# First version of a raw-semaphore, five-engine kernel for two residual linear layers: per-batch sign-adjusted weight, per-batch low-rank adapter, float32r hi/lo split matmuls, double-buffered batches

A Trainium2 kernel in raw Bass, reviewed for correctness before it was run.

## The reference

~~~python
import numpy as np
import jax
import jax.numpy as jnp
def _softmax(x, axis=-1):
    return jax.nn.softmax(x, axis=axis)
def _gelu(x):
    return jax.nn.gelu(x, approximate=True)
def _silu(x):
    return jax.nn.silu(x)
def _sigmoid(x):
    return jax.nn.sigmoid(x)
def _layernorm(x, axis=-1, eps=1e-05):
    m = jnp.mean(x, axis=axis, keepdims=True)
    v = jnp.var(x, axis=axis, keepdims=True)
    return (x - m) / jnp.sqrt(v + eps)
def _scatter_add(tgt, idx, src, axis=0):
    return tgt.at[idx].add(src)
def _segment_sum(src, seg, n):
    return jax.ops.segment_sum(src, seg, n)
kernel_name = 'mk_cond_resid_d2_seqx_r4_108ae1'
def setup_inputs(seed: int=0):
    np.random.seed(seed)
    _w = jnp.asarray
    def _rec_inputs():
        import jax
        import jax.numpy as jnp
        _rk = jax.random.key(seed)
        x = 7.22e-05 + 1 * jax.random.normal(jax.random.fold_in(_rk, 1), (8, 256, 1024), jnp.float32)
        _lenS = 256 - jax.random.randint(jax.random.fold_in(_rk, 7), (8,), 0, max(1, 256 // 4) + 1, jnp.int32)
        _lenS2 = 256 - jax.random.randint(jax.random.fold_in(_rk, 8), (8,), 0, max(1, 256 // 4) + 1, jnp.int32)
        condB_coeff = 0.00219231 + 0.0100837 * jax.random.normal(jax.random.fold_in(_rk, 11), (8,), jnp.float32)
        itok_B_6_15 = jax.random.randint(jax.random.fold_in(_rk, 13), (8,), 6, 16, jnp.int32)
        _validS = jnp.arange(256)[None, :] < _lenS[:, None]
        _validS2 = jnp.arange(256)[None, :] < _lenS2[:, None]
        _causal = jnp.tril(jnp.ones((256, 256), dtype=bool))
        mask_Bx4096x4096_ik1 = jnp.where(jnp.ones((8, 1024, 1024), dtype=bool), 1, 0).astype(jnp.int32)
        return (x, condB_coeff, itok_B_6_15, mask_Bx4096x4096_ik1)
    x, condB_coeff, itok_B_6_15, mask_Bx4096x4096_ik1 = _rec_inputs()
    def _L0_cond_setup():
        import jax, jax.numpy as jnp
        import numpy as np
        B, S, D_IN, D_OUT = (4, 128, 1024, 1024)
        key = jax.random.key(seed)
        k1, k2, k3, k4, k5 = jax.random.split(key, 5)
        hidden_states = jax.random.normal(k1, (B, S, D_IN), dtype=jnp.float32)
        W = jax.random.normal(k2, (D_OUT, D_IN), dtype=jnp.float32) * 0.02
        b = jax.random.normal(k3, (D_OUT,), dtype=jnp.float32) * 0.02
        coeff = jax.random.normal(k4, (B,), dtype=jnp.float32) * 0.01
        mask = jax.random.randint(k5, (B, D_IN, D_OUT), 0, 2, dtype=jnp.int32)
        return {'hidden_states': hidden_states, 'W': W, 'b': b, 'coeff': coeff, 'mask': mask}
    _L0_cond_all = _L0_cond_setup()
    _L0_cond_in = {k: v for k, v in _L0_cond_all.items() if k in ('W', 'b')}
    del _L0_cond_all
    def _L1_cond_setup():
        import jax, jax.numpy as jnp
        import numpy as np
        B, S, D_IN, D_OUT = (4, 512, 1024, 1024)
        RANK, MAX_LORAS = (16, 32)
        key = jax.random.key(seed)
        ks = jax.random.split(key, 6)
        x = jax.random.normal(ks[0], (B, S, D_IN), dtype=jnp.float32)
        adapter_ids = jax.random.randint(ks[1], (B,), 0, MAX_LORAS)
        base_weight = jax.random.normal(ks[2], (D_OUT, D_IN), dtype=jnp.float32) * D_IN ** (-0.5)
        base_bias = jax.random.normal(ks[3], (D_OUT,), dtype=jnp.float32) * 0.01
        lora_A_w = jax.random.normal(ks[4], (MAX_LORAS, RANK, D_IN), dtype=jnp.float32) * D_IN ** (-0.5)
        lora_B_w = jax.random.normal(ks[5], (MAX_LORAS, D_OUT, RANK), dtype=jnp.float32) * RANK ** (-0.5)
        return {'x': x, 'adapter_ids': adapter_ids, 'base_weight': base_weight, 'base_bias': base_bias, 'lora_A_w': lora_A_w, 'lora_B_w': lora_B_w}
    _L1_cond_all = _L1_cond_setup()
    _L1_cond_in = {k: v for k, v in _L1_cond_all.items() if k in ('base_weight', 'base_bias', 'lora_A_w', 'lora_B_w')}
    del _L1_cond_all
    return {'x': x, 'condB_coeff': condB_coeff, 'itok_B_6_15': itok_B_6_15, 'mask_Bx4096x4096_ik1': mask_Bx4096x4096_ik1, 'L0_cond_W': _L0_cond_in['W'], 'L0_cond_b': _L0_cond_in['b'], 'L1_cond_base_weight': _L1_cond_in['base_weight'], 'L1_cond_base_bias': _L1_cond_in['base_bias'], 'L1_cond_lora_A_w': _L1_cond_in['lora_A_w'], 'L1_cond_lora_B_w': _L1_cond_in['lora_B_w']}
def reference(x, condB_coeff, itok_B_6_15, mask_Bx4096x4096_ik1, L0_cond_W, L0_cond_b, L1_cond_base_weight, L1_cond_base_bias, L1_cond_lora_A_w, L1_cond_lora_B_w):
    import jax
    import jax.numpy as jnp
    def _L0_cond_ref(hidden_states, W, b, coeff, mask):
        import jax, jax.numpy as jnp
        import numpy as np
        B, S, D_IN, D_OUT = (4, 128, 1024, 1024)
        output = jnp.einsum('bsi,oi->bso', hidden_states, W) + b
        sign = (2 * mask - 1).astype(hidden_states.dtype)
        diff = jnp.einsum('bsi,bio->bso', hidden_states, sign)
        return output + diff * coeff[:, None, None]
    def _L1_cond_ref(x, adapter_ids, base_weight, base_bias, lora_A_w, lora_B_w):
        import jax, jax.numpy as jnp
        import numpy as np
        B, S, D_IN, D_OUT = (4, 512, 1024, 1024)
        RANK, MAX_LORAS = (16, 32)
        result = jnp.einsum('bsd,od->bso', x, base_weight) + base_bias
        A = lora_A_w[adapter_ids]
        Bw = lora_B_w[adapter_ids]
        h = jnp.einsum('bsd,brd->bsr', x, A)
        lora_out = jnp.einsum('bsr,bor->bso', h, Bw)
        result = result + lora_out
        return result.astype(x.dtype)
    x = x + _L0_cond_ref(x, L0_cond_W, L0_cond_b, condB_coeff, mask_Bx4096x4096_ik1)
    x = x + _L1_cond_ref(x, itok_B_6_15, L1_cond_base_weight, L1_cond_base_bias, L1_cond_lora_A_w, L1_cond_lora_B_w)
    return x
_drawn_inputs = setup_inputs
def setup_inputs(seed=0):
    import zlib
    import numpy as np
    out = dict(_drawn_inputs(seed))
    spreads = {}
    factors = {'L0_cond_b': 3.499, 'L1_cond_base_bias': 8.0}
    for name, (base, spread) in spreads.items():
        noise = np.random.default_rng([zlib.crc32(name.encode()), seed]).standard_normal(out[name].shape)
        drawn = base * np.exp(spread * noise) if base else spread * noise
        out[name] = jnp.asarray(drawn.astype(out[name].dtype))
    for name, factor in factors.items():
        out[name] = (out[name] * factor).astype(out[name].dtype)
    return out
~~~

## The kernel

A first version; none has passed the check yet.

The kernel computes y = x + x·(W0ᵀ + coeff·sign(mask)) + b0 and then z = y + y·W1ᵀ + b1 + adapter(y) for eight batches. Every fp32 operand is split into a float32r high part and low part, so that three fast matmuls give nearly fp32 precision. A prologue transposes W0 and W1 and sorts the adapters into DRAM scratch. A software pipeline then overlaps the first layer of one batch with the second layer of the previous one, using a five-slot load ring, double-buffered rows and adapters, and hand-counted semaphores.

~~~python
from contextlib import ExitStack
import concourse.bass as bass
from concourse import mybir
F32 = mybir.dt.float32
F32R = mybir.dt.float32r
I32 = mybir.dt.int32
ALU = mybir.AluOpType
ACT = mybir.ActivationFunctionType
AX_X = mybir.AxisListType.X
P = 128
Q = 32
HALF = 512
def two_layer_kernel(nc, x, coeff, ids, mask, W0, b0, W1, b1, lora_a, lora_b, out):
    NB, S, D = x.shape
    NL, R, _ = lora_a.shape
    KT = D // P
    ST = S // P
    OH = D // HALF
    KG = D // HALF
    TG = HALF // P
    SLOTS = 5
    WS = 4
    UB = 3
    assert (NB, S, D, R) == (8, 256, 1024, 16) and NB * R == P
    last = NB - 1
    pieces = [("x", 0)] + [("w0", 0, p) for p in range(4)]
    for j in range(4):
        pieces += [("m", j), ("w0", 1, j)]
    pieces += [("x", 1)]
    for j in range(4):
        pieces += [("m", 4 + j), ("w1", 0, j)]
    pieces += [("a",), ("b",), ("b1",)] + [("w1", 1, p) for p in range(4)]
    LEAD = len(pieces)
    batch_pieces = [("x", 0), ("x", 1)] + [("m", k) for k in range(KT)]
    PER = len(batch_pieces)
    assert PER % SLOTS == 0
    WEIGHT = {"x": 64, "m": 16, "w0": 16, "w1": 16, "a": 16 * NB, "b": 16 * NB, "b1": 16}
    place, filled = {}, [0] * SLOTS
    for n, piece in enumerate(pieces):
        filled[n % SLOTS] += WEIGHT[piece[0]]
        place[piece] = (n % SLOTS, filled[n % SLOTS])
    def slot_of(j):
        return (LEAD + j) % SLOTS
    gain = [sum(WEIGHT[batch_pieces[j][0]] for j in range(PER) if slot_of(j) == s) for s in range(SLOTS)]
    def landed_at(b, piece):
        if isinstance(b, int) and b == 0:
            return place[piece]
        j = batch_pieces.index(piece)
        s = slot_of(j)
        upto = sum(WEIGHT[batch_pieces[i][0]] for i in range(j + 1) if slot_of(i) == s)
        return s, (b - 1) * gain[s] + filled[s] + upto
    units = []
    for p in range(4):
        units += [("w0", 0, p, h) for h in range(2)]
    for j in range(4):
        units += [("w0", 1, j, h) for h in range(2)]
    for j in range(4):
        units += [("w1", 0, j, h) for h in range(2)]
    units += [("a", 0), ("a", 1), ("b", 0), ("b", 1)]
    for p in range(4):
        units += [("w1", 1, p, h) for h in range(2)]
    number = {u: n for n, u in enumerate(units)}
    W0_UNITS = sum(u[0] == "w0" for u in units)
    scratch_a = nc.dram_tensor("adapter_a_parts", [NB, P, KT * 2 * R], F32).ap()
    scratch_b = nc.dram_tensor("adapter_b_parts", [2, P, D], F32).ap()
    with ExitStack() as ctx:
        def sb(name, shape, dt=F32):
            return ctx.enter_context(nc.sbuf_tensor(name, shape, dt))
        def sem(name):
            return ctx.enter_context(nc.semaphore(name))
        load = sb("load", [P, SLOTS, D])
        w0t = sb("w0t", [P, KT, D])
        w1hi = sb("w1hi", [P, KT, D], F32R)
        w1lo = sb("w1lo", [P, KT, D], F32R)
        whi = sb("whi", [P, WS, D], F32R)
        wlo = sb("wlo", [P, WS, D], F32R)
        xt = sb("xt", [P, TG, S])
        xhi = sb("xhi", [P, KT, S], F32R)
        xlo = sb("xlo", [P, KT, S], F32R)
        xy = sb("xy", [P, 2, ST, D])
        yhi = sb("yhi", [P, ST, KT, P], F32R)
        ylo = sb("ylo", [P, ST, KT, P], F32R)
        bias0 = sb("bias0", [P, D])
        bias1lo = sb("bias1lo", [P, D], F32R)
        cs = sb("cs", [P, NB])
        id_row = sb("id_row", [1, NB], I32)
        ident = sb("ident", [P, P])
        at = sb("at", [P, 2, KT, 2 * R], F32R)
        bt = sb("bt", [P, 2, D], F32R)
        hsum = sb("hsum", [P, ST, R])
        ht = sb("ht", [P, S], F32R)
        a_stage = yhi[:, :, :, :].rearrange("p s k m -> p (s k m)").rearrange("p (b k r) -> p b k r", b=NB, k=KT)
        b_stage = ylo[:, :, :, :].rearrange("p s k m -> p (s k m)").rearrange("p (h o) -> p h o", h=2)
        b_sorted_view = xt[:, :, :].rearrange("p t m -> p (t m)")
        ps = ctx.enter_context(nc.psum_tensor("ps", [P, 8, HALF], F32))
        ACC, ZB, TR, SM = 0, 4, 6, 7
        UNIT_BANKS = (ZB, ZB + 1, TR)
        HT0 = 128
        landed = [sem(f"landed{s}") for s in range(SLOTS)]
        ids_in = sem("ids_in")
        coeff_in = sem("coeff_in")
        bias0_in = sem("bias0_in")
        x_in = sem("x_in")
        parts_stored = sem("parts_stored")
        bias1_moved = sem("bias1_moved")
        at_in = sem("at_in")
        bt_in = sem("bt_in")
        z_stored = sem("z_stored")
        ident_set = sem("ident_set")
        zeros_set = sem("zeros_set")
        ones_set = sem("ones_set")
        xb_added = sem("xb_added")
        unit_turned = sem("unit_turned")
        w0_copied = sem("w0_copied")
        parts_hi = sem("parts_hi")
        parts_lo = sem("parts_lo")
        b_sorted = sem("b_sorted")
        bias1_hi = sem("bias1_hi")
        bias1_lo = sem("bias1_lo")
        x_turned = sem("x_turned")
        x_hi = sem("x_hi")
        x_lo = sem("x_lo")
        sign_made = sem("sign_made")
        w_made = sem("w_made")
        w_hi = sem("w_hi")
        w_lo = sem("w_lo")
        w_used = sem("w_used")
        acc_done = sem("acc_done")
        y_made = sem("y_made")
        y_turned = sem("y_turned")
        y_hi = sem("y_hi")
        y_lo = sem("y_lo")
        h_done = sem("h_done")
        h_summed = sem("h_summed")
        h_turned = sem("h_turned")
        h_hi = sem("h_hi")
        h_lo = sem("h_lo")
        z_done = sem("z_done")
        z_made = sem("z_made")
        block = ctx.enter_context(nc.Block())
        def arrived(eng, b, piece):
            s, v = landed_at(b, piece)
            eng.wait_ge(landed[s], v)
            return s
        def split_count(u):
            return u + 1 - min(u + 1, W0_UNITS)
        def split_views(u, part):
            kind = units[u][0]
            bank = ps[:, UNIT_BANKS[u % UB], :]
            if kind == "w1":
                _, g, p, h = units[u]
                k0 = g * TG + 2 * h
                w = (w1hi, w1lo)[part]
                return w[:, k0:k0 + 2, 2 * P * p:2 * P * (p + 1)], bank.rearrange("p (k o) -> p k o", k=2)
            h = units[u][1]
            if kind == "a":
                dst = a_stage[:, :, 4 * h:4 * h + 4, part * R:(part + 1) * R].rearrange("p b k r -> p k b r")
                return dst, bank.rearrange("p (k b r) -> p k b r", k=4, b=NB)
            dst = b_stage[:, part, :].rearrange("p (m o) -> p o m", o=8)[:, 4 * h:4 * h + 4, :]
            return dst, bank.rearrange("p (o m) -> p o m", o=4)
        @block.sync
        def _(sp):
            names = []
            def start(s, b, piece):
                kind = piece[0]
                if kind == "x":
                    for a in range(4):
                        c0 = piece[1] * HALF + a * P
                        src = x[bass.ds(b, 1), :, c0:c0 + P].rearrange("e (n q) f -> (e q) n f", q=Q)
                        dst = load[a * Q:(a + 1) * Q, s, :].rearrange("q (n f) -> q n f", f=P)
                        sp.dma_start(dst, src).then_inc(landed[s], 16)
                elif kind == "m":
                    g, t = piece[1] // TG, piece[1] % TG
                    src = mask[bass.ds(b, 1)].rearrange("e (g j t) o -> (e g) t j o", g=KG, t=TG)[g, t]
                    sp.dma_start(load[:, s, :].bitcast(I32), src).then_inc(landed[s], 16)
                elif kind in ("w0", "w1"):
                    w = W0 if kind == "w0" else W1
                    _, g, p = piece
                    src = w[2 * P * p:2 * P * (p + 1), g * HALF:(g + 1) * HALF].rearrange("(t q) f -> q t f", q=P)
                    sp.dma_start(load[:, s, :].rearrange("p (t f) -> p t f", t=2), src).then_inc(landed[s], 16)
                elif kind == "a":
                    for e in range(NB):
                        src = lora_a[bass.ds(names[e], 1)].rearrange("e r d -> (e r) d")
                        sp.dma_start(load[e * R:(e + 1) * R, s, :], src).then_inc(landed[s], 16)
                elif kind == "b":
                    for e in range(NB):
                        src = lora_b[bass.ds(names[e], 1)].rearrange("e (p o) r -> (e p) (o r)", p=P)
                        sp.dma_start(load[:, s, e * P:(e + 1) * P], src).then_inc(landed[s], 16)
                else:
                    sp.dma_start(load[96:97, s, :], b1.rearrange("(e o) -> e o", e=1)).then_inc(landed[s], 16)
            def slot_free(b, piece):
                kind = piece[0]
                if kind == "x":
                    sp.wait_ge(x_turned, 2 * b + piece[1] + 1)
                elif kind == "m":
                    sp.wait_ge(w_lo, KT * b + piece[1] + 1)
                elif kind == "b1":
                    sp.wait_ge(bias1_lo, 1)
                elif kind == "b":
                    sp.wait_ge(b_sorted, 1)
                else:
                    sp.wait_ge(unit_turned, number[(*piece, 1)] + 1)
            def start_batch_piece(b, j, first):
                if j >= SLOTS:
                    slot_free(b, batch_pieces[j - SLOTS])
                elif first:
                    slot_free(0, pieces[LEAD + j - SLOTS])
                else:
                    slot_free(b - 1, batch_pieces[PER + j - SLOTS])
                start(slot_of(j), b, batch_pieces[j])
            def load_rows(b, p, wait):
                if wait:
                    sp.wait_ge(z_stored, 64 * (b - 1))
                src = x[bass.ds(b, 1)].rearrange("e (t q) d -> (e q) t d", q=P)
                sp.dma_start(xy[:, p], src).then_inc(x_in, 16)
            def load_adapter(b, p, wait):
                if wait:
                    sp.wait_ge(z_done, 4 * (b - 1))
                src = scratch_a[bass.ds(b, 1)].rearrange("e p f -> (e p) f")
                sp.dma_start(at[:, p].rearrange("p k r -> p (k r)").bitcast(F32), src).then_inc(at_in, 16)
                for row, part in ((0, 0), (32, 0), (64, 1)):
                    src = scratch_b[part, bass.ds(b * R, R), :]
                    sp.dma_start(bt[row:row + R, p, :].bitcast(F32), src).then_inc(bt_in, 16)
            def store_z(b, p, st, oh):
                sp.wait_ge(z_made, 4 * b + 2 * st + oh + 1)
                dst = out[bass.ds(b, 1), st * P:(st + 1) * P, oh * HALF:(oh + 1) * HALF].rearrange("e q o -> (e q) o")
                sp.dma_start(dst, xy[:, p, st, oh * HALF:(oh + 1) * HALF]).then_inc(z_stored, 16)
            def step(b, p, first=False, end=False):
                q = 1 - p
                if not end:
                    for j in range(5):
                        start_batch_piece(b + 1, j, first)
                    start_batch_piece(b + 1, 5, first)
                    start_batch_piece(b + 1, 6, first)
                if not first:
                    store_z(b - 1, q, 1, 0)
                if not end:
                    start_batch_piece(b + 1, 7, first)
                if not first:
                    store_z(b - 1, q, 1, 1)
                if not end:
                    start_batch_piece(b + 1, 8, first)
                    load_rows(b + 1, q, not first)
                    load_adapter(b + 1, q, not first)
                store_z(b, p, 0, 0)
                if not end:
                    start_batch_piece(b + 1, 9, first)
                store_z(b, p, 0, 1)
            sp.dma_start(id_row[:, :], ids.rearrange("(e b) -> e b", e=1)).then_inc(ids_in, 16)
            for n, piece in enumerate(pieces):
                if n >= SLOTS:
                    slot_free(0, pieces[n - SLOTS])
                if n == 5:
                    sp.dma_start(cs[:, :], coeff.rearrange("(e b) -> e b", e=1).to_broadcast([P, NB])).then_inc(coeff_in, 16)
                if piece == ("a",):
                    sp.wait_ge(ids_in, 16)
                    for e in range(NB):
                        names.append(sp.value_load(id_row[0:1, e:e + 1], min_val=0, max_val=NL - 1))
                start(n % SLOTS, 0, piece)
                if piece == ("m", 4):
                    sp.dma_start(bias0[:, :], b0.rearrange("(e o) -> e o", e=1).to_broadcast([P, D])).then_inc(bias0_in, 16)
                    load_rows(0, 0, False)
            sp.wait_ge(parts_lo, split_count(number[("b", 1)]))
            sp.dma_start(scratch_a.rearrange("b p f -> p b f"), a_stage.rearrange("p b k r -> p b (k r)").bitcast(F32)).then_inc(parts_stored, 16)
            sp.dma_start(scratch_b.rearrange("h p o -> p h o"), b_stage.bitcast(F32)).then_inc(parts_stored, 16)
            sp.wait_ge(bias1_lo, 1)
            sp.wait_ge(zeros_set, 1)
            sp.wait_ge(bias1_hi, 2)
            for p in range(2):
                sp.dma_start(bt[97:98, p, :].bitcast(F32), bias1lo[96:97, :].bitcast(F32)).then_inc(bias1_moved, 16)
            sp.wait_ge(parts_stored, 32)
            load_adapter(0, 0, False)
            step(0, 0, first=True)
            with sp.Fori(0, (NB - 2) // 2) as i:
                step(2 * i + 1, 1)
                step(2 * i + 2, 0)
            step(last, 1, end=True)
            store_z(last, 1, 1, 0)
            store_z(last, 1, 1, 1)
            sp.wait_ge(z_stored, 64 * NB)
        @block.gpsimd
        def _(pool):
            nc.gpsimd.memset(ident[:, :], 0.0).then_inc(ident_set, 1)
            pool.wait_ge(ident_set, 1)
            nc.gpsimd.affine_select(out=ident[:, :], in_=ident[:, :], compare_op=ALU.not_equal, fill=1.0, base=0,
                                    pattern=[[-1, P]], channel_multiplier=1).then_inc(ident_set, 1)
            nc.gpsimd.memset(bt[:, :, :].bitcast(F32), 0.0).then_inc(zeros_set, 1)
            nc.gpsimd.memset(ht[:, :].bitcast(F32), 0.0).then_inc(zeros_set, 1)
            pool.wait_ge(zeros_set, 2)
            nc.gpsimd.memset(ht[96:98, :].bitcast(F32), 1.0).then_inc(ones_set, 1)
            pool.wait_ge(bias0_in, 16)
            def add_bias0(b, p):
                pool.wait_ge(x_in, 16 * (b + 1))
                for st in range(ST):
                    nc.gpsimd.tensor_tensor(xy[:, p, st, :], xy[:, p, st, :], bias0[:, :], ALU.add).then_inc(xb_added, 1)
            add_bias0(0, 0)
            with pool.Fori(0, (NB - 2) // 2) as i:
                add_bias0(2 * i + 1, 1)
                add_bias0(2 * i + 2, 0)
            add_bias0(last, 1)
        @block.scalar
        def _(act):
            def copy_w0(u):
                _, g, p, h = units[u]
                act.wait_ge(unit_turned, u + 1)
                k0 = g * TG + 2 * h
                nc.scalar.activation(w0t[:, k0:k0 + 2, 2 * P * p:2 * P * (p + 1)],
                                     ps[:, UNIT_BANKS[u % UB], :].rearrange("p (k o) -> p k o", k=2),
                                     ACT.Copy).then_inc(w0_copied, 1)
            def split_hi(u):
                act.wait_ge(unit_turned, u + 1)
                dst, src = split_views(u, 0)
                nc.scalar.activation(dst, src, ACT.Copy).then_inc(parts_hi, 1)
            def sign(b, k):
                s = arrived(act, b, ("m", k))
                nc.scalar.activation(load[:, s, :], load[:, s, :].bitcast(I32), ACT.Copy,
                                     bias=-1.0, scale=2.0).then_inc(sign_made, 1)
            def chunk_hi(b, k, first=False):
                s, _ = landed_at(b, ("m", k))
                act.wait_ge(w_made, KT * b + k + 1)
                if not (first and k < WS):
                    act.wait_ge(w_used, KT * b + k + 1 - WS)
                nc.scalar.activation(whi[:, k % WS, :], load[:, s, :], ACT.Copy).then_inc(w_hi, 1)
            def rows_hi(b, g, first=False):
                act.wait_ge(x_turned, 2 * b + g + 1)
                if not first:
                    act.wait_ge(w_used, KT * b)
                nc.scalar.activation(xhi[:, g * TG:(g + 1) * TG, :], xt[:, :, :], ACT.Copy).then_inc(x_hi, 1)
            def y_parts_hi(b, st, g):
                act.wait_ge(y_turned, 4 * b + 2 * st + g + 1)
                nc.scalar.activation(yhi[:, st, g * TG:(g + 1) * TG, :],
                                     ps[:, TR, :].rearrange("p (k m) -> p k m", k=TG), ACT.Copy).then_inc(y_hi, 1)
            def h_parts_hi(b, st):
                act.wait_ge(h_turned, 2 * b + st + 1)
                for row in (0, 64):
                    nc.scalar.activation(ht[row:row + R, st * P:(st + 1) * P],
                                         ps[0:R, SM, HT0 + st * P:HT0 + (st + 1) * P], ACT.Copy).then_inc(h_hi, 1)
            def step(b, first=False, end=False):
                if not first:
                    sign(b, 7)
                    chunk_hi(b, 4)
                    y_parts_hi(b - 1, 1, 0)
                    chunk_hi(b, 5)
                    y_parts_hi(b - 1, 1, 1)
                    if not end:
                        sign(b + 1, 0)
                    chunk_hi(b, 6)
                    h_parts_hi(b - 1, 1)
                    if not end:
                        sign(b + 1, 1)
                    chunk_hi(b, 7)
                else:
                    sign(b + 1, 0)
                    sign(b + 1, 1)
                if not end:
                    sign(b + 1, 2)
                    rows_hi(b + 1, 0)
                    rows_hi(b + 1, 1)
                    sign(b + 1, 3)
                    chunk_hi(b + 1, 0)
                y_parts_hi(b, 0, 0)
                if not end:
                    sign(b + 1, 4)
                    chunk_hi(b + 1, 1)
                y_parts_hi(b, 0, 1)
                if not end:
                    sign(b + 1, 5)
                h_parts_hi(b, 0)
                if not end:
                    chunk_hi(b + 1, 2)
                    sign(b + 1, 6)
                    chunk_hi(b + 1, 3)
            rows_hi(0, 0, first=True)
            for u in range(8):
                copy_w0(u)
            for j in range(4):
                sign(0, j)
                copy_w0(8 + 2 * j)
                copy_w0(9 + 2 * j)
                chunk_hi(0, j, first=True)
            rows_hi(0, 1, first=True)
            for j in range(4):
                sign(0, 4 + j)
                split_hi(W0_UNITS + 2 * j)
                split_hi(W0_UNITS + 2 * j + 1)
                chunk_hi(0, 4 + j, first=True)
            s = arrived(act, 0, ("b",))
            act.wait_ge(x_lo, 2)
            nc.scalar.activation(b_sorted_view.rearrange("p (o b r) -> p o b r", o=8, b=NB),
                                 load[:, s, :].rearrange("p (b o r) -> p o b r", b=NB, o=8),
                                 ACT.Copy).then_inc(b_sorted, 1)
            for u in range(number[("a", 0)], number[("b", 1)] + 1):
                split_hi(u)
            s = arrived(act, 0, ("b1",))
            act.wait_ge(zeros_set, 1)
            for p in range(2):
                nc.scalar.activation(bt[96:97, p, :], load[96:97, s, :], ACT.Copy).then_inc(bias1_hi, 1)
            for u in range(number[("b", 1)] + 1, len(units)):
                split_hi(u)
            act.wait_ge(parts_stored, 32)
            act.wait_ge(ones_set, 1)
            step(0, first=True)
            with act.Fori(0, (NB - 2) // 2) as i:
                step(2 * i + 1)
                step(2 * i + 2)
            step(last, end=True)
            y_parts_hi(last, 1, 0)
            y_parts_hi(last, 1, 1)
            h_parts_hi(last, 1)
        @block.vector
        def _(dve):
            def split_lo(u):
                dve.wait_ge(parts_hi, split_count(u))
                hi, src = split_views(u, 0)
                lo, _ = split_views(u, 1)
                nc.vector.tensor_tensor(lo, src, hi.bitcast(F32), ALU.subtract).then_inc(parts_lo, 1)
            def turn_rows(b, g):
                s = arrived(dve, b, ("x", g))
                nc.vector.transpose(xt[:, :, :].rearrange("p t (n q) -> p n t q", q=Q),
                                    load[:, s, :].rearrange("p (n i t) -> p n t i", t=TG, i=Q)).then_inc(x_turned, 1)
            def rows_lo(b, g):
                dve.wait_ge(x_hi, 2 * b + g + 1)
                k = slice(g * TG, (g + 1) * TG)
                nc.vector.tensor_tensor(xlo[:, k, :], xt[:, :, :], xhi[:, k, :].bitcast(F32),
                                        ALU.subtract).then_inc(x_lo, 1)
            def make_w(b, k):
                s, _ = landed_at(b, ("m", k))
                dve.wait_ge(sign_made, KT * b + k + 1)
                nc.vector.scalar_tensor_tensor(load[:, s, :], load[:, s, :], cs[:, bass.ds(b, 1)], w0t[:, k, :],
                                               ALU.mult, ALU.add).then_inc(w_made, 1)
            def chunk_lo(b, k):
                s, _ = landed_at(b, ("m", k))
                dve.wait_ge(w_hi, KT * b + k + 1)
                nc.vector.tensor_tensor(wlo[:, k % WS, :], load[:, s, :], whi[:, k % WS, :].bitcast(F32),
                                        ALU.subtract).then_inc(w_lo, 1)
            def make_y(b, p, st, oh):
                dve.wait_ge(xb_added, 2 * b + st + 1)
                if (st, oh) == (ST - 1, OH - 1):
                    dve.wait_ge(w_used, KT * (b + 1))
                else:
                    dve.wait_ge(acc_done, 3 * b + 2 * st + oh + 1)
                rows = xy[:, p, st, oh * HALF:(oh + 1) * HALF]
                nc.vector.tensor_tensor(rows, ps[:, ACC + 2 * st + oh, :], rows, ALU.add).then_inc(y_made, 1)
            def y_parts_lo(b, st, g):
                dve.wait_ge(y_hi, 4 * b + 2 * st + g + 1)
                k = slice(g * TG, (g + 1) * TG)
                nc.vector.tensor_tensor(ylo[:, st, k, :], ps[:, TR, :].rearrange("p (k m) -> p k m", k=TG),
                                        yhi[:, st, k, :].bitcast(F32), ALU.subtract).then_inc(y_lo, 1)
            def sum_h(b, st):
                dve.wait_ge(h_done, 2 * b + st + 1)
                nc.vector.tensor_reduce(hsum[:, st, :],
                                        ps[:, SM, st * 2 * R:(st + 1) * 2 * R].rearrange("p (j r) -> p r j", j=2),
                                        AX_X, ALU.add).then_inc(h_summed, 1)
            def h_parts_lo(b, st):
                dve.wait_ge(h_hi, 2 * (2 * b + st + 1))
                nc.vector.tensor_tensor(ht[32:32 + R, st * P:(st + 1) * P],
                                        ps[0:R, SM, HT0 + st * P:HT0 + (st + 1) * P],
                                        ht[0:R, st * P:(st + 1) * P].bitcast(F32), ALU.subtract).then_inc(h_lo, 1)
            def make_z(b, p, st, oh):
                dve.wait_ge(z_done, 4 * b + 2 * st + oh + 1)
                rows = xy[:, p, st, oh * HALF:(oh + 1) * HALF]
                nc.vector.tensor_tensor(rows, ps[:, ZB + oh, :], rows, ALU.add).then_inc(z_made, 1)
            def step(b, p, first=False, end=False):
                q = 1 - p
                if not first:
                    make_w(b, 7)
                    chunk_lo(b, 4)
                    y_parts_lo(b - 1, 1, 0)
                    chunk_lo(b, 5)
                    y_parts_lo(b - 1, 1, 1)
                    if not end:
                        make_w(b + 1, 0)
                    chunk_lo(b, 6)
                    sum_h(b - 1, 1)
                    h_parts_lo(b - 1, 1)
                    if not end:
                        make_w(b + 1, 1)
                    chunk_lo(b, 7)
                    if not end:
                        make_w(b + 1, 2)
                        turn_rows(b + 1, 0)
                    make_y(b, p, 0, 0)
                    make_y(b, p, 0, 1)
                else:
                    make_w(b + 1, 0)
                    make_w(b + 1, 1)
                    make_w(b + 1, 2)
                    turn_rows(b + 1, 0)
                if not end:
                    rows_lo(b + 1, 0)
                if not first:
                    make_y(b, p, 1, 0)
                    make_y(b, p, 1, 1)
                if not end:
                    turn_rows(b + 1, 1)
                    rows_lo(b + 1, 1)
                    make_w(b + 1, 3)
                    chunk_lo(b + 1, 0)
                if not first:
                    make_z(b - 1, q, 1, 0)
                y_parts_lo(b, 0, 0)
                if not end:
                    make_w(b + 1, 4)
                    chunk_lo(b + 1, 1)
                y_parts_lo(b, 0, 1)
                if not end:
                    make_w(b + 1, 5)
                if not first:
                    make_z(b - 1, q, 1, 1)
                sum_h(b, 0)
                h_parts_lo(b, 0)
                if not end:
                    chunk_lo(b + 1, 2)
                    make_w(b + 1, 6)
                    chunk_lo(b + 1, 3)
                make_z(b, p, 0, 0)
                if end:
                    y_parts_lo(b, 1, 0)
                    y_parts_lo(b, 1, 1)
                make_z(b, p, 0, 1)
            turn_rows(0, 0)
            rows_lo(0, 0)
            dve.wait_ge(coeff_in, 16)
            for j in range(4):
                if j == 0:
                    dve.wait_ge(w0_copied, W0_UNITS // 2)
                make_w(0, j)
                chunk_lo(0, j)
            turn_rows(0, 1)
            rows_lo(0, 1)
            dve.wait_ge(w0_copied, W0_UNITS)
            for j in range(4):
                make_w(0, 4 + j)
                split_lo(W0_UNITS + 2 * j)
                split_lo(W0_UNITS + 2 * j + 1)
                chunk_lo(0, 4 + j)
            for u in range(number[("a", 0)], number[("b", 1)] + 1):
                split_lo(u)
            s, _ = place[("b1",)]
            dve.wait_ge(bias1_hi, 1)
            nc.vector.tensor_tensor(bias1lo[96:97, :], load[96:97, s, :], bt[96:97, 0, :].bitcast(F32),
                                    ALU.subtract).then_inc(bias1_lo, 1)
            for st in range(ST):
                for oh in range(OH):
                    make_y(0, 0, st, oh)
            for u in range(number[("b", 1)] + 1, len(units)):
                split_lo(u)
            step(0, 0, first=True)
            with dve.Fori(0, (NB - 2) // 2) as i:
                step(2 * i + 1, 1)
                step(2 * i + 2, 0)
            step(last, 1, end=True)
            sum_h(last, 1)
            h_parts_lo(last, 1)
            make_z(last, 1, 1, 0)
            make_z(last, 1, 1, 1)
        @block.tensor
        def _(pe):
            def turn_unit(u):
                bank = UNIT_BANKS[u % UB]
                if u >= UB:
                    if u - UB < W0_UNITS:
                        pe.wait_ge(w0_copied, u - UB + 1)
                    else:
                        pe.wait_ge(parts_lo, split_count(u - UB))
                unit = units[u]
                if unit[0] == "b":
                    pe.wait_ge(b_sorted, 1)
                else:
                    s = arrived(pe, 0, unit[:-1])
                if unit[0] in ("w0", "w1"):
                    h = unit[3]
                    raw = load[:, s, :].rearrange("p (t f) -> p t f", t=2)
                    for t in range(2):
                        if unit[0] == "w0":
                            src = raw[:, t, :].rearrange("p (j c) -> p c j", c=TG)
                            cut = [src[:, 2 * h + c] for c in range(2)]
                        else:
                            cut = [raw[:, t, (2 * h + c) * P:(2 * h + c + 1) * P] for c in range(2)]
                        for c in range(2):
                            at0 = c * 2 * P + t * P
                            op = nc.tensor.transpose(ps[:, bank, at0:at0 + P], cut[c], ident[:, :])
                else:
                    h = unit[1]
                    for c in range(4):
                        if unit[0] == "a":
                            src = load[:, s, (4 * h + c) * P:(4 * h + c + 1) * P]
                        else:
                            src = b_sorted_view[:, (4 * h + c) * P:(4 * h + c + 1) * P]
                        op = nc.tensor.transpose(ps[:, bank, c * P:(c + 1) * P], src, ident[:, :])
                op.then_inc(unit_turned, 1)
            def layer1(b, k, first=False):
                if k % TG == 0:
                    pe.wait_ge(x_lo, 2 * b + k // TG + 1)
                if k == 0 and not first:
                    pe.wait_ge(y_made, 4 * b)
                pe.wait_ge(w_lo, KT * b + k + 1)
                s = k % WS
                for st in range(ST):
                    rows = slice(st * P, (st + 1) * P)
                    for n, (xa, wa) in enumerate(((xhi, whi), (xhi, wlo), (xlo, whi))):
                        for oh in range(OH):
                            op = nc.tensor.matmul(ps[:, ACC + 2 * st + oh, :], xa[:, k, rows],
                                                  wa[:, s, oh * HALF:(oh + 1) * HALF],
                                                  start=(k == 0 and n == 0), stop=(k == KT - 1 and n == 2))
                            if k == KT - 1 and n == 2 and (st, oh) != (ST - 1, OH - 1):
                                op.then_inc(acc_done, 1)
                op.then_inc(w_used, 1)
            def turn_y(b, p, st, g):
                pe.wait_ge(y_made, 4 * b + 2 * st + g + 1)
                n = 4 * b + 2 * st + g
                if isinstance(n, int) and n == 0:
                    pe.wait_ge(parts_lo, split_count(len(units) - 1))
                else:
                    pe.wait_ge(y_lo, n)
                for c in range(TG):
                    k = g * TG + c
                    op = nc.tensor.transpose(ps[:, TR, c * P:(c + 1) * P], xy[:, p, st, k * P:(k + 1) * P], ident[:, :])
                op.then_inc(y_turned, 1)
            def adapter_h(b, p, st):
                pe.wait_ge(at_in, 16 * (b + 1))
                pe.wait_ge(y_lo, 4 * b + 2 * st + 2)
                c0 = st * 2 * R
                for k in range(KT):
                    nc.tensor.matmul(ps[:, SM, c0:c0 + 2 * R], yhi[:, st, k, :], at[:, p, k, :],
                                     start=(k == 0), stop=False, skip_group_check=True)
                    op = nc.tensor.matmul(ps[:, SM, c0:c0 + R], ylo[:, st, k, :], at[:, p, k, 0:R],
                                          start=False, stop=(k == KT - 1), skip_group_check=True)
                op.then_inc(h_done, 1)
            def turn_h(b, st):
                pe.wait_ge(h_summed, 2 * b + st + 1)
                nc.tensor.transpose(ps[0:R, SM, HT0 + st * P:HT0 + (st + 1) * P], hsum[:, st, :],
                                    ident[:, :]).then_inc(h_turned, 1)
            def layer2(b, p, st, oh, ks=range(KT), first=False):
                n = 4 * b + 2 * st + oh
                for k in ks:
                    if k == 0:
                        pe.wait_ge(y_lo, 4 * b + 2 * st + 2)
                        if not first:
                            pe.wait_ge(z_made, n - 1)
                    for i, (ya, wa) in enumerate(((yhi, w1hi), (yhi, w1lo), (ylo, w1hi))):
                        nc.tensor.matmul(ps[:, ZB + oh, :], ya[:, st, k, :], wa[:, k, oh * HALF:(oh + 1) * HALF],
                                         start=(k == 0 and i == 0), stop=False)
                if ks[-1] == KT - 1:
                    pe.wait_ge(bt_in, 48 * (b + 1))
                    pe.wait_ge(h_lo, 2 * b + st + 1)
                    nc.tensor.matmul(ps[:, ZB + oh, :], ht[:, st * P:(st + 1) * P], bt[:, p, oh * HALF:(oh + 1) * HALF],
                                     start=False, stop=True).then_inc(z_done, 1)
            def step(b, p, end=False):
                q = 1 - p
                layer1(b, 0)
                layer1(b, 1)
                turn_y(b - 1, q, 1, 0)
                layer1(b, 2)
                turn_y(b - 1, q, 1, 1)
                layer1(b, 3)
                layer1(b, 4)
                adapter_h(b - 1, q, 1)
                layer1(b, 5)
                turn_h(b - 1, 1)
                layer1(b, 6)
                layer1(b, 7)
                layer2(b - 1, q, 1, 0)
                turn_y(b, p, 0, 0)
                layer2(b - 1, q, 1, 1, range(0, 4))
                turn_y(b, p, 0, 1)
                layer2(b - 1, q, 1, 1, range(4, 8))
                adapter_h(b, p, 0)
                layer2(b, p, 0, 0, range(0, 3))
                turn_h(b, 0)
                layer2(b, p, 0, 0, range(3, 8))
                if end:
                    turn_y(b, p, 1, 0)
                    layer2(b, p, 0, 1, range(0, 4))
                    turn_y(b, p, 1, 1)
                    layer2(b, p, 0, 1, range(4, 8))
                else:
                    layer2(b, p, 0, 1)
            pe.wait_ge(ident_set, 2)
            for u in range(8):
                turn_unit(u)
            for k in range(4):
                turn_unit(8 + 2 * k)
                turn_unit(9 + 2 * k)
                layer1(0, k, first=True)
            for k in range(4, 8):
                turn_unit(8 + 2 * k)
                turn_unit(9 + 2 * k)
                layer1(0, k, first=True)
            for u in range(24, len(units)):
                turn_unit(u)
            turn_y(0, 0, 0, 0)
            turn_y(0, 0, 0, 1)
            adapter_h(0, 0, 0)
            pe.wait_ge(parts_lo, split_count(len(units) - 1))
            layer2(0, 0, 0, 0, range(0, 3), first=True)
            turn_h(0, 0)
            pe.wait_ge(bias1_hi, 2)
            pe.wait_ge(bias1_moved, 32)
            layer2(0, 0, 0, 0, range(3, 8), first=True)
            layer2(0, 0, 0, 1, first=True)
            with pe.Fori(0, (NB - 2) // 2) as i:
                step(2 * i + 1, 1)
                step(2 * i + 2, 0)
            step(last, 1, end=True)
            adapter_h(last, 1, 1)
            layer2(last, 1, 1, 0, range(0, 3))
            turn_h(last, 1)
            layer2(last, 1, 1, 0, range(3, 8))
            layer2(last, 1, 1, 1)
_INS = ["x", "condB_coeff", "itok_B_6_15", "mask_Bx4096x4096_ik1", "L0_cond_W", "L0_cond_b",
        "L1_cond_base_weight", "L1_cond_base_bias", "L1_cond_lora_A_w", "L1_cond_lora_B_w"]
_OUTS = [((8, 256, 1024), "float32")]
def kernel(**inputs):
    import numpy as _np
    import concourse.bacc as _bacc
    from concourse import mybir as _mybir
    from concourse.bass_utils import run_bass_kernel_spmd as _run
    nc = _bacc.Bacc("TRN2", target_bir_lowering=False, num_devices=1, dynamic_dma_scratch_size=1024)
    arrays, args = {}, []
    for name in _INS:
        a = _np.ascontiguousarray(inputs[name])
        arrays[f"in_{name}_dram"] = a
        args.append(nc.dram_tensor(f"in_{name}_dram", a.shape, _mybir.dt.from_np(a.dtype), kind="ExternalInput").ap())
    for i, (shape, dtype) in enumerate(_OUTS):
        dt = _mybir.dt.from_np(_np.dtype(dtype))
        args.append(nc.dram_tensor(f"out_{i}_dram", shape, dt, kind="ExternalOutput").ap())
    two_layer_kernel(nc, *args)
    r = _run(nc, [arrays], core_ids=[0])
    got = tuple(r.results[0][f"out_{i}_dram"] for i in range(len(_OUTS)))
    return got[0]
~~~

## The check

The check is the build for the chip, then a run in the instruction-level simulator with its race detector on. The run must end, and the outputs must be finite and agree with the reference within bounds. The ways it can end:

A. it passes
B. a data race: two accesses to the same memory (SBUF, PSUM or DRAM) that nothing orders, a PSUM bank conflict among them
C. a semaphore race: a wait that different increments can meet, or an increment or clear that is not ordered with a wait and can change what the wait sees
D. deadlock or hang: instructions wait on each other for ever, whether the build finds the cycle, the simulator stops, or the run times out
E. NaN or inf turns up in an output or on the way
F. wrong values: finite, but they differ from the reference by more than the check allows
G. a read of memory that was never written or still holds another tile's data, or an access out of bounds
H. the build refuses the kernel: no space, an operand or instruction that the hardware rules do not allow, or a check of the builder such as low-precision accumulation
I. the chip stops the program with an error

## The review, before the run

**Space.** The SBUF tensors add up to 224,960 bytes per partition. With `dynamic_dma_scratch_size=1024` about 228,352 remain, so they fit. PSUM is exactly eight banks.

**Load ring.** There are 29 lead pieces and 10 per batch on 5 slots, so slots repeat each batch. A slot is refilled only after `slot_free`, so one piece per `landed[s]` is in flight and each wait is for a full total. Slot 4 after `b1` looks thin, because `bias1_lo` needs only one of ACT's two reads. SP's later `sp.wait_ge(bias1_hi, 2)` closes it.

**PSUM.**
- ACC: `layer1` at k=0 waits `y_made` ≥ 4b. `acc_done` gives three increments per batch, and the fourth bank uses `w_used`.
- ZB: the wait `n - 1` covers the bank's use two steps earlier.
- TR: ACT reads, then DVE after `y_hi`, and the next `turn_y` waits `y_lo`.
- Unit banks are held by `w0_copied` or `parts_lo`.
- SM: the next `adapter_h` follows a `layer2` tail that waited `h_lo`. Its 16 matmuls are contiguous on PE, so no other start flag clears bits mid-group.

**Layouts.** `turn_rows` gives partition p, tile (g,t) ↔ feature 512g+4p+t. The mask rows and the strided W0 cuts use the same order. W1 and y use 128k+p. `ht` and `bt` rows pair as hi·Bhi, lo·Bhi, hi·Blo, 1·b1hi and 1·b1lo, and all other rows are zeroed.

**Aliases.** `xt` is reused after `x_lo` ≥ 2 and refilled after the b units' `split_lo`. `yhi`/`ylo` as staging are protected by ACT's `parts_stored` wait, and DVE inherits that through `y_hi`.

**Deadlock.** The SP, ACT, DVE and PE order was followed through the prologue, one steady step and the end step. Every wait is met by earlier work. For example, `make_w(b+1,1)` needs m1, which needs `chunk_lo(b,6)`, and DVE runs that first.

**Counters shared by two buffers.**
- `x_in`: `load_rows(b+1)` follows piece 6, which waits `x_turned` 2(b+1)+2. DVE reaches that only after `make_y(b,1,1)`, hence after Pool saw `x_in` ≥ 16(b+1). Ordered.
- `z_stored`: waited on only when exactly that many stores have been issued. Ordered.
- `at_in` and `bt_in`: least trusted. `load_adapter(b+1)` waits `z_done` ≥ 4b, which proves that batch b−1's adapter had landed. Batch b's adapter DMAs were issued one step earlier, and PE first waits for them in `adapter_h(b, p, 0)`.

SP's other knowledge at that point includes `w_lo` ≥ 8(b+1)+2 from piece 8 and `z_made` ≥ 4b through the stores. DVE emits both before `sum_h(b, 0)`, the first DVE work that depends on `at_in` for batch b. The later waits for piece 9 (`chunk_lo(b+1,2)`) and `store_z(b, p, 0, 0)` would give the order, but both come after `load_adapter`.

With b=0, the question is whether `load_adapter(0)` and `load_adapter(1)` can both be outstanding while PE waits `at_in` ≥ 16 and `bt_in` ≥ 48. If so, either transfer's increments, or a mixture, can meet those waits. The Trainium skill's page "DMA: Bandwidth & Descriptors" says that DMAs from one issuing engine do not complete in FIFO order and asks for one semaphore per in-flight slot. In practice the older transfer lands long before, so values would be right. A detector that treats same-queue DMAs as ordered would accept it.

**Numerics.** The dropped lo·lo terms are tiny, and accumulation is fp32.

**Builder risk.** Float32r operands (`at`, `bt`) are filled by DMA through a float32 bitcast. `cs[:, bass.ds(b, 1)]` is a register-addressed scalar. `adapter_h` passes `skip_group_check=True`.

Chances: A 0.33, B 0.05, C 0.43, D 0.03, E 0.01, F 0.04, G 0.02, H 0.08, I 0.01.

Forecast: C

## The result

The version failed with a data race.

~~~text
RaceCondition: Serialization hazard (Pool instruction with Q7 core 0 writing SBUF partitions 96-111 then Pool instruction with Q7 core 6 writing SBUF partitions 96-111): the earlier instruction is Pool instruction #10 and engine Pool is only synchronized with Pool instructions through #9 when the current instruction issues; two Q7 cores both reading, or both writing, the same 16 SBUF partitions at the same time can corrupt data and hang the Pool engine (seen on trn2 hardware). Make the Pool engine wait for the earlier instruction's completion before it issues the current one.
Earlier instruction:
I-660 :  PL Memset wait:S[zeros_set]>=2 out=[dt.float32@ht_set+24576:[[256, 2], [1, 256]]] mode=Const constant=1065353216  update:S[ones_set]++1
Current instruction:
I-663 :  PL TensorTensor wait:S[x_in]>=16 out=[dt.float32@xy_set:[[4096, 128], [1, 1024]]] in=[dt.float32@xy_set:[[4096, 128], [1, 1024]], dt.float32@bias0_set:[[1024, 128], [1, 1024]]] op=AluOpType.add  update:S[xb_added]++1
~~~

## The repair

A later version passed the same check. Against the failing version:

~~~diff
--- before.py
+++ after.py
@@ -284,14 +284,18 @@
             pool.wait_ge(ident_set, 1)
             nc.gpsimd.affine_select(out=ident[:, :], in_=ident[:, :], compare_op=ALU.not_equal, fill=1.0, base=0,
                                     pattern=[[-1, P]], channel_multiplier=1).then_inc(ident_set, 1)
+            pool.wait_ge(ident_set, 2)
             nc.gpsimd.memset(bt[:, :, :].bitcast(F32), 0.0).then_inc(zeros_set, 1)
+            pool.wait_ge(zeros_set, 1)
             nc.gpsimd.memset(ht[:, :].bitcast(F32), 0.0).then_inc(zeros_set, 1)
             pool.wait_ge(zeros_set, 2)
             nc.gpsimd.memset(ht[96:98, :].bitcast(F32), 1.0).then_inc(ones_set, 1)
+            pool.wait_ge(ones_set, 1)
             pool.wait_ge(bias0_in, 16)
             def add_bias0(b, p):
                 pool.wait_ge(x_in, 16 * (b + 1))
                 for st in range(ST):
+                    pool.wait_ge(xb_added, 2 * b + st)
                     nc.gpsimd.tensor_tensor(xy[:, p, st, :], xy[:, p, st, :], bias0[:, :], ALU.add).then_inc(xb_added, 1)
             add_bias0(0, 0)
             with pool.Fori(0, (NB - 2) // 2) as i:
@@ -416,6 +420,8 @@
                 nc.vector.tensor_tensor(lo, src, hi.bitcast(F32), ALU.subtract).then_inc(parts_lo, 1)
             def turn_rows(b, g):
                 s = arrived(dve, b, ("x", g))
+                if not (isinstance(b, int) and b == 0 and g == 0):
+                    dve.wait_ge(x_lo, 2 * b + g)
                 nc.vector.transpose(xt[:, :, :].rearrange("p t (n q) -> p n t q", q=Q),
                                     load[:, s, :].rearrange("p (n i t) -> p n t i", t=TG, i=Q)).then_inc(x_turned, 1)
             def rows_lo(b, g):
~~~

## Which parts matter

Each of these was run through the same check:

- the repair without its part at lines 287 to 288 (from `nc.gpsimd.memset(bt[:, :, :].bitcast(F32), 0.0).then_inc(zeros_set, 1)`) of the failing version: passed the check
- the repair without its part at lines 295 to 295 (from `nc.gpsimd.tensor_tensor(xy[:, p, st, :], xy[:, p, st, :], bias0[:, :],`) of the failing version: passed the check
- only the part of the repair at lines 291 to 291 (from `pool.wait_ge(bias0_in, 16)`) of the failing version: failed with a data race ("RaceCondition: Single-core race (core 0) / WRITE(xt) without proper synchronization with prior op READ(xt) which is DVE instruction #50, but this WRITE is only synchronized with DVE instructions through #49. / Prior Instruction I-1276 : DVE TensorTensor wait:S[x_hi]>=3 out=[dt.float32r@xlo_set:[[2048, 128], [1, 1024]]] in=[dt.float32@xt_set:[[1024, 128], [1, 1024]], dt.float32@xhi_set:[[2048, 128], [1, 1024]]] op=AluOpType.subtract  update:S[x_lo]++1")
- the repair without its part at lines 419 to 419 (from `nc.vector.transpose(xt[:, :, :].rearrange("p t (n q) -> p n t q", q=Q)`) of the failing version: failed with a data race ("RaceCondition: Single-core race (core 0) / WRITE(xt) without proper synchronization with prior op READ(xt) which is DVE instruction #50, but this WRITE is only synchronized with DVE instructions through #49. / Prior Instruction I-1296 : DVE TensorTensor wait:S[x_hi]>=3 out=[dt.float32r@xlo_set:[[2048, 128], [1, 1024]]] in=[dt.float32@xt_set:[[1024, 128], [1, 1024]], dt.float32@xhi_set:[[2048, 128], [1, 1024]]] op=AluOpType.subtract  update:S[x_lo]++1")
- only the part of the repair at lines 287 to 288 (from `nc.gpsimd.memset(bt[:, :, :].bitcast(F32), 0.0).then_inc(zeros_set, 1)`) of the failing version: failed with a data race, as before
- only the part of the repair at lines 295 to 295 (from `nc.gpsimd.tensor_tensor(xy[:, p, st, :], xy[:, p, st, :], bias0[:, :],`) of the failing version: failed with a data race, as before

## Why

**The reported fault.** The Pool program writes ones into two rows of `ht` with `nc.gpsimd.memset(ht[96:98, :].bitcast(F32), 1.0).then_inc(ones_set, 1)`. It then waits only for DMAs, `pool.wait_ge(bias0_in, 16)` and `pool.wait_ge(x_in, 16 * (b + 1))`, and issues a 128-partition add on `xy`. No Pool wait names `ones_set`.

The message fits these lines. The earlier output, `ht_set+24576:[[256, 2], [1, 256]]`, has 24576 = 96 × 256, so it is two partitions starting at 96. The current instruction waits `x_in` ≥ 16, so b is 0. It carries that wait, so it is the st = 0 add.

The two instructions touch different tensors, `ht` and `xy`, so no byte is shared. The objection is to cores. The message has Q7 core 0 writing partitions 96-111 for the narrow memset and core 6 writing them for the add. The last proof that Pool holds is `pool.wait_ge(zeros_set, 2)`, which covers the memset of all of `ht`. That agrees with "only synchronized with Pool instructions through #9" while the memset of ones is #10.

Neither DMA wait supplies the missing order. SP issues `load_rows(0, 0, False)` and the `bias0` load without waiting for `ones_set`. The wait on it in the printed code is ACT's `act.wait_ge(ones_set, 1)`, which comes later and tells Pool nothing before the first add.

**A second fault behind it.** With only `pool.wait_ge(ones_set, 1)` added, the check stopped at a write of `xt`. The prior reader waits `x_hi` ≥ 3. Since `rows_lo` waits 2b + g + 1, that reader is `rows_lo(1, 0)`. In `step(0, 0, first=True)` the next DVE instruction is `turn_rows(1, 1)`, because `make_y` is skipped when `first` is set.

`turn_rows` waits only for its load to land, and the landing of x piece 1 does not depend on `rows_lo(1, 0)`. DVE does know that `turn_rows(1, 0)` finished, since `x_hi` 3 follows `x_turned` 3. That is consistent with "through #49" while the read is #50.

**What the repair does.** `pool.wait_ge(ones_set, 1)` removes the Pool hazard. It makes Pool wait for the memset itself, which is what the message asks for.

`dve.wait_ge(x_lo, 2 * b + g)` removes the `xt` race. `rows_lo` raises `x_lo` once per call, so the value for `turn_rows(1, 1)` is 3, which means `rows_lo(1, 0)` is complete. Leaving this part out brought the `xt` race back. Both lines are real orderings on completion semaphores, so they cure the faults and do not merely silence the check.

The waits beside the `bt` memset and `pool.wait_ge(xb_added, 2 * b + st)` order neither pair that the messages name. The check passed with each left out in turn. Each alone left a data race: the first proves only instructions before the memset of ones, and the second waits for 0 at the first add.

**Not settled.** The repair with just the `ones_set` and `x_lo` waits is not run, although the two passing runs suggest it would do. The repair without the `ones_set` wait alone, and the `x_lo` wait alone, are not run. The failures marked "as before" have no printed message. Whether loop trips would also raise the `xt` race, with two `make_y` calls between the read and the write, is not run. That the narrow memset is given to core 0 is known only from the message, which does not say why.

## On a chip

The tool message says that two Q7 cores writing the same 16 partitions at once can corrupt data and hang the Pool engine, "seen on trn2 hardware", and the GPSIMD skill page confirms that consecutive Pool instructions are no barrier between cores. Whether the memset would still be running when the `x_in` DMA lands was not measured, so harm from this kernel is possible but not shown. For the `xt` race nothing shown measures a write that follows another VectorE instruction's read; between two VectorE instructions the skill reports stale data only for reads after writes.

## The review in hindsight

The forecast was C at 0.43, with B at 0.05. The deadlock paragraph says "The SP, ACT, DVE and PE order was followed" and leaves Pool out. The review as printed shows no walk of Pool's own program for order between its instructions. Six lines of it show a two-partition memset at 96 followed by a full-width add with only DMA waits between, although the pair of `ht` memsets just above has an own-engine wait.

The core assignment could not be read from the code. The missing completion wait could.

The review also wrote "`xt` is reused after `x_lo` ≥ 2 and refilled after the b units' `split_lo`". That closes the reuse as staging for the adapter, but not `turn_rows(1, 1)` directly after `rows_lo(1, 0)`. The review names no proof of completion between DVE's own instructions there, while it demanded proof from SP's DMAs.

The place it trusted least, the shared `at_in` and `bt_in`, is untouched by the repair, and the repaired version passed.

## What to carry to other kernels

In hand-synchronised code, walk every engine's own stream, GpSimd included, and ask of each instruction that touches memory an earlier one used (on GpSimd, partitions an earlier one used) which wait proves that the earlier one completed; on VectorE and GpSimd, being next in the same queue is not that proof. On GpSimd, look hardest where a narrow instruction with its own start partition stands beside a full-width one, even when they touch different tensors. On VectorE, check each buffer that one instruction reads and the next overwrites. The peeled first step deserves its own check, because work skipped there can bring such a pair together.
